# A change to a kernel

A Trainium2 kernel in Tile for eight cores. Each change is traced through the code before it is run; then its result is given, and at the end why.

## The inputs

From the reference program:

~~~python
kernel_name = 'mk_seq_postln_d1_jaxref_r8_1ad984'
~~~

The reference program's inputs, by name, type and shape, before any split over the cores:

~~~text
L0_attn_x: bfloat16 [8, 512, 256]
L0_attn_Wq: bfloat16 [256, 256]
L0_attn_Wk: bfloat16 [64, 256]
L0_attn_Wv: bfloat16 [64, 256]
L0_attn_Wo: bfloat16 [256, 256]
L0_ffn_w_gate: bfloat16 [256, 1024]
L0_ffn_w_up: bfloat16 [256, 1024]
L0_ffn_w_down: bfloat16 [1024, 256]
~~~

## The kernel

This version passes the check below.

~~~python
import numpy as np
import ml_dtypes
import concourse.bass as bass
import concourse.tile as tile
from concourse import mybir
BF = mybir.dt.bfloat16
F32 = mybir.dt.float32
A = mybir.AluOpType
F = mybir.ActivationFunctionType
SCALE = 8.0 ** -0.5
EPS = 1e-5
S_MAX = 76.0
NQM = 3
S, D, H, G = 512, 256, 32, 8
SETS = [(0, 0), (0, 1), (0, 2), (1, 0), (1, 1), (1, 2), (2, 0), (2, 1)]
DUM = (10, 4, 24, 4, 0, 0, 10)
BLOCKS = [(0, 128), (128, 128), (256, 128), (384, 128)]
def input_shard_spec():
    return {"L0_attn_x": (("core_a", "core_b", "hbm"), None, None)}
def _consts():
    ident = np.eye(128, dtype=np.float32)
    pq = np.zeros((128, 256), np.float32)
    for i in range(3):
        for r in range(4):
            for d in range(8):
                rho, col = 32 * i + 8 * r + d, 32 * r + 8 * i + d
                pq[rho, col] = 1.0
                e, sgn = (d - 4, 1.0) if d >= 4 else (d + 4, -1.0)
                pq[32 * i + 8 * r + e, 128 + col] = sgn
    pkv = np.zeros((128, 192), np.float32)
    for g in range(G):
        for d in range(8):
            c = 8 * g + d
            pkv[c, c] = 1.0
            e, sgn = (d - 4, 1.0) if d >= 4 else (d + 4, -1.0)
            pkv[8 * g + e, 64 + c] = sgn
            pkv[64 + c, 128 + c] = 1.0
    sel = np.zeros((128, 8, 128), np.float32)
    ones = np.zeros((128, 24), np.float32)
    par_of = (np.arange(128) // 32) % 2
    ones[:, 16] = par_of == 0
    ones[:, 17] = par_of == 1
    for s, (t, i) in enumerate(SETS):
        for r in range(4):
            for d in range(8):
                sel[8 * s + d, s, 32 * r + 8 * i + d] = 1.0
                sel[64 + 8 * s + d, s, 32 * r + 8 * i + d] = 1.0
            ones[32 * r + 24 + i, 2 * s + r % 2] = 1.0
            ones[32 * r + 27 + i, 2 * s + r % 2] = 1.0
    ksel = np.zeros((128, 8), np.float32)
    for c in range(128):
        ksel[c, c % 64 // 8] = 1.0 / (8.0 * S_MAX ** 2)
    blk = np.kron(np.eye(16), np.ones((8, 8))).astype(np.float32)
    inv = 1.0 / 10000.0 ** (np.arange(0, 8, 2, dtype=np.float32) / 8)
    fr = np.einsum("i,j->ij", np.arange(S, dtype=np.float32), inv.astype(np.float32))
    emb = np.concatenate([fr, fr], -1)
    cos = np.tile(np.cos(emb).T, (16, 1))
    sin = np.tile(np.sin(emb).T, (16, 1))
    kcs = np.concatenate([cos[:64], sin[64:]], 0)
    return ident, pq, pkv, ones, cos, sin, kcs, sel, ksel, blk
def kernel(tc, ins, outs):
    nc = tc.nc
    out = outs[0]
    x = ins["L0_attn_x"]
    ident, pq, pkv, ones, cos, sin, kcs, sel, ksel, blk = _consts()
    bf = ml_dtypes.bfloat16
    cat = lambda *ps: np.ascontiguousarray(np.concatenate(ps, 1))
    c_a = nc.inline_tensor(cat(ident, pkv, ksel).astype(bf), name="c_a")
    c_b = nc.inline_tensor(cat(kcs).astype(bf), name="c_b")
    c_c = nc.inline_tensor(cat(pq, cos[:, :128], sin[:, :128], sel[:, 0, :], blk).astype(bf), name="c_c")
    c_d = nc.inline_tensor(cat(cos[:, 128:], sin[:, 128:]).astype(bf), name="c_d")
    c_e = nc.inline_tensor(cat(sel[:, 1:].reshape(128, 896)).astype(bf), name="c_e")
    c_f = nc.inline_tensor(np.ascontiguousarray(ones), name="c_f")
    import contextlib
    with contextlib.ExitStack() as es:
        cp = es.enter_context(tc.tile_pool(name="const", bufs=1))
        wp = es.enter_context(tc.tile_pool(name="work", bufs=2))
        pp = es.enter_context(tc.tile_pool(name="probs", bufs=4))
        psS = es.enter_context(tc.tile_pool(name="psS", bufs=2, space=bass.MemoryType.PSUM))
        psM = es.enter_context(tc.tile_pool(name="psM", bufs=4, space=bass.MemoryType.PSUM))
        ms = contextlib.ExitStack()
        ms.enter_context(tc.manual_schedule(engines={mybir.EngineType.PE, mybir.EngineType.Activation, mybir.EngineType.DVE, mybir.EngineType.Pool}))
        ca = cp.tile([128, 328], BF, name="ca")
        kcst = cp.tile([128, S], BF, name="kcst")
        cc_ = cp.tile([128, 768], BF, name="cc_")
        trig = cp.tile([128, 2, 384], BF, name="trig")
        ce = cp.tile([128, 896], BF, name="ce")
        selt = ce[:, 0:896].rearrange("p (a s) -> p a s", a=7)
        onesf = cp.tile([128, 24], F32, name="onesf")
        xs = cp.tile([128, 4, D], BF, name="xs")
        wq = cp.tile([96, 3, D], BF, name="wq")
        wkv = cp.tile([128, D], BF, name="wkv")
        wo = cp.tile([128, 2, D], BF, name="wo")
        wg = cp.tile([128, 2, 1024], BF, name="wg")
        wu = cp.tile([128, 2, 1024], BF, name="wu")
        wd = cp.tile([128, 2, 4, D], BF, name="wd")
        xv = x[0, :, :].rearrange("(t p) d -> p t d", p=128)
        nc.scalar.dma_start(out=ca[:], in_=c_a[:, :])
        nc.sync.dma_start(out=wkv[:64, :], in_=ins["L0_attn_Wk"][:, :])
        nc.sync.dma_start(out=wkv[64:, :], in_=ins["L0_attn_Wv"][:, :])
        nc.scalar.dma_start(out=xs[:, 0:2, :], in_=xv[:, 0:2, :])
        nc.sync.dma_start(out=xs[:, 2:4, :], in_=xv[:, 2:4, :])
        nc.scalar.dma_start(out=kcst[:], in_=c_b[:, :])
        nc.sync.dma_start(out=wq[:, 0:2, :], in_=ins["L0_attn_Wq"][0:192, :].rearrange("(t p) d -> p t d", p=96))
        nc.sync.dma_start(out=cc_[:], in_=c_c[:, :])
        nc.sync.dma_start(out=onesf[:], in_=c_f[:, :])
        nc.sync.dma_start(out=wq[:64, 2, :], in_=ins["L0_attn_Wq"][192:256, :])
        nc.sync.dma_start(out=ce[:], in_=c_e[:, :])
        nc.sync.dma_start(out=trig[:], in_=c_d[:, :].rearrange("p (a s) -> p a s", a=2))
        nc.sync.dma_start(out=wo[:], in_=ins["L0_attn_Wo"][:, :].rearrange("(t p) d -> p t d", p=128))
        nc.sync.dma_start(out=wg[:], in_=ins["L0_ffn_w_gate"][:, :].rearrange("(t p) i -> p t i", p=128))
        nc.sync.dma_start(out=wu[:], in_=ins["L0_ffn_w_up"][:, :].rearrange("(t p) i -> p t i", p=128))
        nc.sync.dma_start(out=wd[:], in_=ins["L0_ffn_w_down"][:, :].rearrange("(h j r) n -> j h r n", h=2, r=4))
        idt = ca[:, 0:128]
        pkvt = ca[:, 128:320]
        pqt = cc_[:, 0:256]
        trig0 = cc_[:, 256:512].rearrange("p (a s) -> p a s", a=2)
        sel0 = cc_[:, 512:640]
        blkt = cc_[:, 640:768]
        kselt = ca[:, 320:328]
        zero = cp.tile([128, 512], BF, name="zero")
        nc.vector.memset(zero[:], 0.0)
        mhalf = cp.tile([128, 1], F32, name="mhalf")
        nc.gpsimd.memset(mhalf[:], -0.5)
        id2 = cp.tile([128, 128], BF, name="id2")
        nc.gpsimd.tensor_scalar(id2[:], idt, 2.0, None, op0=A.mult)
        xT = cp.tile([128, 2, S], BF, name="xT")
        wqT = cp.tile([128, 3, 2, 256], BF, name="wqT")
        wkvT = cp.tile([128, 2, 192], BF, name="wkvT")
        woT = cp.tile([128, 2, D], BF, name="woT")
        QT = cp.tile([128, 3, S], BF, name="QT")
        KR = cp.tile([128, S], BF, name="KR")
        KF = cp.tile([128, 8, S], BF, name="KF")
        KPa = cp.tile([128, 9, 2, S], BF, name="KPa")
        KP = [[KPa[:, i, j, :] for j in range(2)] for i in range(8)]
        V = cp.tile([128, 4, G + 1, 9], BF, name="V")
        nc.gpsimd.memset(V[:, :, 0:G, 8:9], 1.0)
        sqk = cp.tile([128, S], BF, name="sqk")
        km = cp.tile([128, 1], BF, name="km")
        kr = cp.tile([128, 1], F32, name="kr")
        cl = cp.tile([128, 1], F32, name="cl")
        qm = cp.tile([128, NQM], F32, name="qm")
        fl = cp.tile([128, NQM], BF, name="fl")
        sqa = cp.tile([128, 128], BF, name="sqa")
        QG = cp.tile([128, 3, 128], BF, name="QG")
        QG1 = cp.tile([128, 128], BF, name="QG1")
        fli = cp.tile([1, 1], mybir.dt.int32, name="fli")
        onesb = cp.tile([128, 1], BF, name="onesb")
        nc.gpsimd.memset(onesb[:], 1.0)
        tiny = cp.tile([128, 1], BF, name="tiny")
        nc.gpsimd.memset(tiny[:], 1e-20)
        work = [0.0]
        def mm(o_, l_, r_, start, stop):
            nc.tensor.matmul(o_, l_, r_, start=start, stop=stop)
            n = 1
            for k in r_.shape[1:]:
                n *= k
            work[0] += n * l_.shape[0] / 128.0
        def tr(o_, i_, id_):
            nc.tensor.transpose(o_, i_, id_)
            work[0] += i_.shape[1] * i_.shape[0] / 128.0
        def warm(dst, n):
            if n <= 0:
                return
            nc.tensor.matmul(dst, zero[:, 0:128], zero[:, 0:n], start=True, stop=True)
            work[0] += n
        du = psM.tile([128, 512], F32, name="du", tag="om")
        for _ in range(6):
            warm(du[:], 512)
        pkw = psM.tile([128, 2, 192], F32, name="pkw", tag="om")
        for kt in range(2):
            mm(pkw[:, kt, :], wkv[:, kt * 128:(kt + 1) * 128], pkvt, True, True)
        nc.vector.tensor_copy(wkvT[:], pkw[:])
        pt = [psM.tile([128, 2, 256], BF, name="ptx", tag="om") for _ in range(2)]
        for hf in range(2):
            for tt in range(2):
                for kt in range(2):
                    tr(pt[hf][:, kt, tt * 128:(tt + 1) * 128], xs[:, 2 * hf + tt, kt * 128:(kt + 1) * 128], idt)
        nc.vector.tensor_copy(xT[:, :, 0:256], pt[0][:])
        nc.scalar.copy(xT[:, :, 256:512], pt[1][:])
        scA = psS.tile([128, 1024], F32, name="sc", tag="sc")
        scB = psS.tile([128, 1024], F32, name="sc", tag="sc")
        def wq_t(t, dst):
            n = 96 if t < 2 else 64
            for kt in range(2):
                mm(dst[:, kt * 256:(kt + 1) * 256], wq[:n, t, kt * 128:(kt + 1) * 128], pqt[:n, :], True, True)
        def q_mm(t, c0, cn, da, dr):
            for o_, lo in ((da, 0), (dr, 128)):
                for kt in range(2):
                    mm(o_, wqT[:, t, kt, lo:lo + 128], xT[:, kt, c0:c0 + cn], kt == 0, kt == 1)
        def q_rope(dst, pa, pr, shape, cos_, sin_, between=lambda: None):
            ta = wp.tile([128, 384], BF, name="ta")
            tb = wp.tile([128, 384], BF, name="tb")
            n = 1
            for k in shape:
                n *= k
            va, vb = ta[:, 0:n], tb[:, 0:n]
            if len(shape) == 2:
                va, vb = (v.rearrange("p (t q) -> p t q", t=shape[0]) for v in (va, vb))
            nc.vector.tensor_tensor(va, pa, cos_, op=A.mult)
            nc.vector.tensor_tensor(vb, pr, sin_, op=A.mult)
            between()
            nc.vector.tensor_tensor(dst, va, vb, op=A.add)
        pka = psM.tile([128, 512], F32, name="pka", tag="om")
        for hf in range(2):
            for kt in range(2):
                mm(pka[:, hf * 256:(hf + 1) * 256], wkvT[:, kt, 0:128], xT[:, kt, hf * 256:(hf + 1) * 256], kt == 0, kt == 1)
        for hf in range(2):
            cs = slice(hf * 256, (hf + 1) * 256)
            nc.vector.tensor_tensor(KR[:, cs], pka[:, cs], kcst[:, cs], op=A.mult)
        for hf in range(2):
            cs = slice(hf * 256, (hf + 1) * 256)
            nc.vector.tensor_tensor(sqk[:, cs], KR[:, cs], KR[:, cs], op=A.mult)
        wq_t(0, scA[:, 0:512])
        nc.scalar.copy(wqT[:, 0].rearrange("p k c -> p (k c)"), scA[:, 0:512])
        w1 = psM.tile([128, 512], F32, name="w1", tag="om")
        w2 = psM.tile([128, 512], F32, name="w2", tag="om")
        wq_t(1, w1[:])
        nc.scalar.copy(wqT[:, 1].rearrange("p k c -> p (k c)"), w1[:])
        pk = psM.tile([128, 512], F32, name="pk", tag="om")
        kmp = psM.tile([128, 512], F32, name="kmp", tag="om")
        mm(pk[:], sel0, KR[:], True, True)
        q_mm(0, 0, 128, scB[:, 0:128], scB[:, 128:256])
        mm(kmp[:, 127:128], idt, tiny[:], True, True)
        for kt in range(4):
            mm(kmp[:, 8 * kt:8 * kt + 8], sqk[:, kt * 128:(kt + 1) * 128], kselt, True, True)
        nc.vector.tensor_reduce(km[:], kmp[:, 0:32], axis=mybir.AxisListType.X, op=A.max)
        wq_t(2, w2[:])
        mm(kmp[:, 128:256], km[:, 0:1].to_broadcast([128, 128]), idt, True, True)
        nc.scalar.activation(sqa[:], scB[:, 0:128], F.Square)
        nc.scalar.activation(KP[0][0], pk[:], F.Identity, scale=onesf[:, 16:17], bias=onesf[:, 0:1])
        nc.scalar.activation(KP[0][1], pk[:], F.Identity, scale=onesf[:, 17:18], bias=onesf[:, 1:2])
        mm(kmp[:, 256:384], blkt, sqa[:], True, True)
        q_rope(QT[:, 0, 0:128], scB[:, 0:128], scB[:, 128:256], (128,), trig0[:, 0, :], trig0[:, 1, :],
               lambda: nc.vector.tensor_reduce(kr[:], kmp[:, 127:256], axis=mybir.AxisListType.X, op=A.max))
        nc.vector.reciprocal(cl[:], kr[:])
        def gate(dst, n2, src):
            nc.vector.scalar_tensor_tensor(dst, n2, cl[:], src, op0=A.is_le, op1=A.mult)
        def qmax(k, n2):
            nc.vector.tensor_reduce(qm[:, k:k + 1], n2, axis=mybir.AxisListType.X, op=A.max)
        gate(QG[:, 0, :], kmp[:, 256:384], QT[:, 0, 0:128])
        nc.vector.tensor_copy(wqT[:, 2].rearrange("p k c -> p (k c)"), w2[:])
        qmax(0, kmp[:, 256:384])
        for _ in range(3):
            warm(scA[:, 512:1024], 512)
        sqs = [cp.tile([128, 384], BF, name="sqs%d" % t) for t in range(3)]
        def n2_tile():
            return psM.tile([128, 384], F32, name="n2", tag="om")
        def norms_b():
            n2 = n2_tile()
            qv = QT[:, 1:3, 0:128]
            nc.vector.tensor_tensor(sqs[2][:, 0:256].rearrange("p (t q) -> p t q", t=2), qv, qv, op=A.mult)
            yield
            mm(n2[:, 0:256], blkt, sqs[2][:, 0:256], True, True)
            gate(QG[:, 1:3, :], n2[:, 0:256].rearrange("p (t q) -> p t q", t=2), qv)
            qmax(1, n2[:, 0:256])
        def square(t):
            nc.vector.tensor_tensor(sqs[t][:], QT[:, t, 128:512], QT[:, t, 128:512], op=A.mult)
        def norm_first():
            yield
            n2 = n2_tile()
            mm(n2[:, 0:128], blkt, sqs[0][:, 0:128], True, True)
            gate(QG1[:], n2[:, 0:128], QT[:, 0, 128:256])
            square(1)
            nc.gpsimd.tensor_tensor(sqs[1][:], sqs[1][:], sqs[0][:], op=A.add)
        def norm_last():
            yield
            n2 = n2_tile()
            mm(n2[:], blkt, sqs[1][:], True, False)
            mm(n2[:], blkt, sqs[2][:], False, True)
            qmax(2, n2[:])
            nc.vector.tensor_scalar(fl[:], qm[:], cl[:], None, op0=A.is_gt)
            mids.append(any_flag())
        def any_flag():
            yield
            ct = psM.tile([1, NQM], F32, name="ct", tag="om")
            mm(ct[:], onesb[:], fl[:], True, True)
            nc.vector.tensor_reduce(fli[:], ct[:], axis=mybir.AxisListType.X, op=A.max)
        def start(g):
            next(g)
            mids.append(g)
        def setup_rest():
            def kp_set(s, tag, engs):
                pk = psM.tile([128, 512], F32, name="pk", tag="om")
                mm(pk[:], selt[:, s - 1, :], KR[:], True, True)
                nc.vector.tensor_copy(KF[:, s, :], pk[:])
                for par in range(2):
                    engs[par].tensor_scalar(KP[s][par], KF[:, s, :], onesf[:, 16 + par:17 + par], onesf[:, 2 * s + par:2 * s + par + 1], op0=A.mult, op1=A.add)
            kp_set(1, "u", (nc.vector, nc.gpsimd))
            pv = psM.tile([128, 4, 64], F32, name="pv", tag="om")
            for kt in range(4):
                for k2 in range(2):
                    mm(pv[:, kt, :], xT[:, k2, kt * 128:(kt + 1) * 128], wkvT[:, k2, 128:192], k2 == 0, k2 == 1)
            nc.vector.tensor_copy(V[:, :, 0:G, 0:8], pv[:].rearrange("p k (g d) -> p k g d", g=G))
            yield
            kp_set(2, "om", (nc.gpsimd, nc.gpsimd))
            yield
            pa = psM.tile([128, 4, 128], F32, name="pa", tag="om")
            for t in (1, 2):
                q_mm(t, 0, 128, pa[:, t - 1, :], pa[:, t + 1, :])
            q_rope(QT[:, 1:3, 0:128], pa[:, 0:2, :], pa[:, 2:4, :], (2, 128), *(trig0[:, k:k + 1, :].to_broadcast([128, 2, 128]) for k in range(2)))
            nb = norms_b()
            next(nb)
            yield
            kp_set(3, "om", (nc.gpsimd, nc.gpsimd))
            yield
            tag = ["g", "u"]
            next(nb, None)
            for step in (4, "q0", 5, 6, "q1", 7, "q2"):
                if isinstance(step, int):
                    kp_set(step, "om", (nc.vector if step == 6 else nc.gpsimd, nc.gpsimd))
                    if step == 6:
                        square(0)
                    elif step == 7:
                        start(norm_first())
                else:
                    t = int(step[1])
                    pa = psM.tile([128, 384], F32, name="pa", tag="om")
                    pr = psM.tile([128, 384], F32, name="pr", tag="om")
                    for o_, lo in ((pa, 0), (pr, 128)):
                        for kt in range(2):
                            mm(o_[:], wqT[:, t, kt, lo:lo + 128], xT[:, kt, 128:512], kt == 0, kt == 1)
                        if lo == 0:
                            yield
                    q_rope(QT[:, t, 128:512], pa[:], pr[:], (384,), trig[:, 0, :], trig[:, 1, :])
                    if t == 2:
                        square(2)
                        mids.append(norm_last())
                yield
            pt = psM.tile([128, 2, D], BF, name="pto", tag="om")
            for kt in range(2):
                for ot in range(2):
                    tr(pt[:, kt, ot * 128:(ot + 1) * 128], wo[:, ot, kt * 128:(kt + 1) * 128], idt)
            nc.vector.tensor_copy(woT[:], pt[:])
        def qsrc(chunk, t, p, b0, bn):
            if chunk < 16:
                return QG[p:p + 64, t, :]
            if chunk <= GATE + 1:
                return QG1[p:p + 64, :]
            return QT[p:p + 64, t, b0:b0 + bn]
        def scores(chunk, pad):
            bi, b0, bn, heads, last = chunks[chunk]
            sc = psS.tile([128, 1024], F32, name="sc", tag="sc")
            if pad > 0:
                warm(sc[:, 0:pad], pad)
            fill_scores(sc, heads, lambda t, p: qsrc(chunk, t, p, b0, bn))
            return sc
        def fill_scores(sc, heads, q_of):
            scv = sc[:].rearrange("p (b k q) -> p b k q", b=2, k=4)
            s, r = divmod(heads[0], 4)
            for kt in range(4):
                for b in range(2):
                    p = 64 * b
                    mm(scv[:, b, kt, :], KP[s][r][p:p + 64, kt * 128:(kt + 1) * 128], q_of(SETS[s][0], p), True, True)
        def exp(sc):
            pr = pp.tile([128, 1024], BF, name="pr")
            nc.scalar.activation(pr[:], sc[:], F.Exp, scale=SCALE)
            return pr[:].rearrange("p (b k n) -> p b k n", b=2, k=4)
        def av(o, pr, heads, bn):
            for b in range(2):
                h = heads[0] + 2 * b
                for kt in range(4):
                    mm(o[:, h if bn == 128 else h // 2, :], pr[:, b, kt, :], V[:, kt, h // 4, :], kt == 0, kt == 3)
        def ln_stats(y, n, eps, between=lambda: None):
            st = wp.tile([128, 6], F32, name="st")
            mv = wp.tile([128, 2], F32, name="mv")
            ve = wp.tile([128, 1], F32, name="ve")
            rs = wp.tile([128, 1], F32, name="rs")
            nc.vector.bn_stats(st[:n, :], y)
            between()
            nc.vector.bn_aggr(mv[:n, :], st[:n, :])
            between()
            nc.vector.tensor_scalar(ve[:n, :], mv[:n, 1:2], eps, None, op0=A.add)
            nc.gpsimd.tensor_tensor(rs[:n, :], ve[:n, :], mhalf[:n, :], op=A.pow)
            return mv, rs
        def ln_apply(dst, y, n, mr):
            nc.vector.tensor_scalar(dst, y, mr[0][:n, 0:1], mr[1][:n, :], op0=A.subtract, op1=A.mult)
        def act_apply(dst, y, n, mr):
            nm = wp.tile([128, 1], F32, name="nm")
            nc.gpsimd.tensor_scalar(nm[:n, :], mr[0][:n, 0:1], mr[1][:n, :], -1.0, op0=A.mult, op1=A.mult)
            nc.scalar.activation(dst, y, F.Identity, scale=mr[1][:n, :], bias=nm[:n, :])
        ffn_done = [0]
        tail = [False]
        fill = [lambda: None]
        def post(bi, o):
            b0 = BLOCKS[bi][0]
            def gap(n=1):
                for _ in range(n):
                    yield
            rd = wp.tile([128, H], F32, name="rd")
            on = wp.tile([128, 256], BF, name="on")
            nc.vector.reciprocal(rd[:], o[:, 0:H, 8])
            nc.vector.tensor_tensor(on[:].rearrange("p (h d) -> p h d", d=8), o[:, 0:H, 0:8], rd[:].unsqueeze(2).to_broadcast([128, H, 8]), op=A.mult)
            yield
            yield from gap(2 if bi else 1)
            pt = psM.tile([128, 2, 128], BF, name="pt2", tag="om")
            for kt in range(2):
                tr(pt[:, kt, :], on[:, kt * 128:(kt + 1) * 128], idt)
            oT = wp.tile([128, 2, 128], BF, name="oT")
            nc.vector.tensor_copy(oT[:], pt[:])
            yield from gap()
            pw = psM.tile([128, D], F32, name="pwo", tag="om")
            for kt in range(2):
                mm(pw[:, kt * 128:(kt + 1) * 128], xT[:, kt, b0:b0 + 128], idt, kt == 0, False)
            for kt in range(2):
                mm(pw[:], oT[:, kt, :], woT[:, kt, :], False, kt == 1)
            x1 = wp.tile([128, D], BF, name="x1", bufs=3)
            mr = ln_stats(pw[:], 128, EPS)
            yield
            ln_apply(x1[:], pw[:], 128, mr)
            yield from gap(2)
            pt = psM.tile([128, 2, 128], BF, name="pt3", tag="om")
            for kt in range(2):
                tr(pt[:, kt, :], x1[:, kt * 128:(kt + 1) * 128], idt)
            x1T = wp.tile([128, 2, 128], BF, name="x1T")
            nc.vector.tensor_copy(x1T[:], pt[:])
            yield
            while ffn_done[0] < bi:
                yield
            hs = []
            for hf in range(2):
                pg = psM.tile([128, 512], F32, name="pg", tag="om")
                pgv = pg[:].rearrange("p (r q) -> p r q", r=4)
                for r0 in (0, 2):
                    gate_up(pgv, wg, [(hf, r0), (hf, r0 + 1)], r0, x1T, 0, 128)
                    yield
                th = wp.tile([128, 512], F32, name="th")
                nc.scalar.activation(th[:], pg[:], F.Tanh, scale=0.5)
                pu = psM.tile([128, 512], F32, name="pu", tag="om")
                puv = pu[:].rearrange("p (r q) -> p r q", r=4)
                gate_up(puv, wu, [(hf, 0), (hf, 1)], 0, x1T, 0, 128)
                yield
                gate_up(puv, wu, [(hf, 2), (hf, 3)], 2, x1T, 0, 128)
                if hf == 1 and tail[0]:
                    yield
                g1 = wp.tile([128, 512], F32, name="g1")
                h = wp.tile([128, 512], F32, name="h", bufs=4)
                a = wp.tile([128, 512], F32, name="a", bufs=4)
                nc.vector.scalar_tensor_tensor(g1[:], th[:], 1.0, pg[:], op0=A.add, op1=A.mult)
                if hf == 1 and tail[0]:
                    yield
                nc.vector.tensor_tensor(h[:], g1[:], pu[:], op=A.mult)
                if hf == 1 and tail[0]:
                    yield
                if hf == 1 and tail[0]:
                    nc.scalar.activation(a[:], h[:], F.Abs)
                else:
                    absolute(a, h)
                if hf == 1:
                    ffn_done[0] += 1
                yield
                hh = wp.tile([128, 1, 4, 128], BF, name="hh", tag="hh", bufs=3)
                for _ in sparsify(hh, h, a, 1, 128, nc.gpsimd):
                    if hf == 1 and tail[0]:
                        yield
                hs.append(hh)
            yield
            pd = psM.tile([128, D], F32, name="pd", tag="om")
            for kt in range(2):
                mm(pd[:, kt * 128:(kt + 1) * 128], x1T[:, kt, :], id2[:], kt == 0, False)
            for hf in range(2):
                for r in range(4):
                    mm(pd[:], hs[hf][:, 0, r, :], wd[:, hf, r, :], False, hf == 1 and r == 3)
                    if r == 1:
                        yield
                if hf == 0:
                    yield from gap(3 if not tail[0] else 1)
            ob = cp.tile([128, D], BF, name="ob%d" % bi)
            mr = ln_stats(pd[:], 128, 4 * EPS, fill[0])
            yield
            if tail[0]:
                act_apply(ob[:], pd[:], 128, mr)
            else:
                ln_apply(ob[:], pd[:], 128, mr)
            yield
            send(bi, ob, b0, 128)
        def absolute(a, h):
            i32 = mybir.dt.int32
            nc.vector.tensor_scalar(a[:].bitcast(i32), h[:].bitcast(i32), 0x7FFFFFFF, None, op0=A.bitwise_and)
        def gate_up(dst, w, tiles, k0, x1T, q0, qn):
            for k, (hf, r) in enumerate(tiles):
                for kt in range(2):
                    mm(dst[:, k0 + k, :], w[:, kt, bass.ds(hf * 512 + r, 128, step=4)], x1T[:, kt, q0:q0 + qn], kt == 0, kt == 1)
        def sparsify(hh, h, a, g, n, eng):
            av_ = a[:].rearrange("p (g u v q) -> p g u v q", g=g, u=2, v=2)
            mx = wp.tile([128, 256], F32, name="mx")
            mn = wp.tile([128, 256], F32, name="mn")
            mxv, mnv = (t[:].rearrange("p (g u q) -> p g u q", g=g, u=2) for t in (mx, mn))
            lo = wp.tile([128, 128], F32, name="lo")
            hi = wp.tile([128, 128], F32, name="hi")
            th2 = wp.tile([128, 128], F32, name="th2")
            lov, hiv = (t[:].rearrange("p (g q) -> p g q", g=g) for t in (lo, hi))
            mk = wp.tile([128, g, 4, n], BF, name="mk", tag="mk")
            a4, h4 = (t[:].rearrange("p (g r q) -> p g r q", g=g, r=4) for t in (a, h))
            thb = th2[:].rearrange("p (g q) -> p g q", g=g).unsqueeze(2).to_broadcast([128, g, 4, n])
            nc.vector.tensor_tensor(mxv, av_[:, :, :, 0, :], av_[:, :, :, 1, :], op=A.max)
            yield
            nc.vector.tensor_tensor(mnv, av_[:, :, :, 0, :], av_[:, :, :, 1, :], op=A.min)
            yield
            nc.vector.tensor_tensor(lov, mxv[:, :, 0], mxv[:, :, 1], op=A.min)
            yield
            nc.vector.tensor_tensor(hiv, mnv[:, :, 0], mnv[:, :, 1], op=A.max)
            yield
            nc.vector.tensor_tensor(th2[:], lo[:], hi[:], op=A.max)
            yield
            nc.vector.tensor_tensor(mk[:], a4, thb, op=A.is_ge)
            yield
            if eng is None:
                for k in range(g):
                    nc.vector.tensor_tensor(hh[:, k], mk[:, k], h4[:, k], op=A.mult)
            else:
                for k in range(g):
                    eng.tensor_tensor(hh[:, k], mk[:, k], h4[:, k], op=A.mult)
        def send(i, ob, t0, n):
            ev = every[i]
            coll.remote_dma_broadcast_einops(ev[:], ob[:], remote_sem=coll.sems[i], repeat="R p f -> S p R f")
            coll.wait_inc(coll.sems[i], 16, acquire=[ev[:]])
            nc.sync.dma_start(out=out[:, t0:t0 + n, :].rearrange("r p f -> p r f"), in_=ev[:])
        x1T3 = cp.tile([128, 2, 128], BF, name="x1T3")
        oT3 = cp.tile([128, 2, 128], BF, name="oT3")
        on3 = cp.tile([128, 256], BF, name="on3")
        rd3 = cp.tile([128, H], F32, name="rd3")
        pw3 = []
        def normalize(o, k):
            hs = slice(16 * k, 16 * k + 16)
            nc.vector.reciprocal(rd3[:, hs], o[:, hs, 8])
            nc.vector.tensor_tensor(on3[:, 128 * k:128 * k + 128].rearrange("p (h d) -> p h d", d=8), o[:, hs, 0:8],
                                    rd3[:, hs].unsqueeze(2).to_broadcast([128, 16, 8]), op=A.mult)
        def early_last(b0, o):
            normalize(o, 0)
            yield
            yield
            yield
            pt = psM.tile([128, 128], BF, name="pt2", tag="om")
            tr(pt[:], on3[:, 0:128], idt)
            nc.vector.tensor_copy(oT3[:, 0, :], pt[:])
            yield
            yield
            pw = psM.tile([128, D], F32, name="pwo", tag="om")
            for kt in range(2):
                mm(pw[:, kt * 128:(kt + 1) * 128], xT[:, kt, b0:b0 + 128], idt, kt == 0, False)
            mm(pw[:], oT3[:, 0, :], woT[:, 0, :], False, False)
            pw3.append(pw)
        def last_block(b0, o, s2):
            dz = psS.tile([128, 1024], F32, name="dz", tag="sc")
            pt = psS.tile([128, 4, 128], BF, name="ptl", tag="sc")
            ptb = psM.tile([128, 128], BF, name="ptb", tag="om")
            def dummy(n, dst=None, w=128):
                for _ in range(n):
                    warm((dz if dst is None else dst)[:, 0:w], w)
            normalize(o, 1)
            dummy(DUM[0])
            tr(pt[:, 0, :], on3[:, 128:256], idt)
            nc.scalar.copy(oT3[:, 1, :], pt[:, 0, :])
            sw = wp.tile([128, 1], F32, name="sw")
            nc.scalar.activation(sw[:], mhalf[:], F.Silu)
            s2()
            dummy(DUM[1])
            pw = pw3[0]
            mm(pw[:], oT3[:, 1, :], woT[:, 1, :], False, True)
            mr = ln_stats(pw[:], 128, EPS)
            s2(2)
            dummy(DUM[2])
            x1 = wp.tile([128, D], BF, name="x1", bufs=3)
            for kt in range(2):
                cs = slice(kt * 128, kt * 128 + 128)
                ln_apply(x1[:, cs], pw[:, cs], 128, mr)
                px = (pt[:, 1, :], ptb[:])[kt]
                tr(px, x1[:, cs], idt)
                nc.scalar.copy(x1T3[:, kt, :], px)
            dummy(DUM[3])
            s2(7)
            gts = [psS.tile([128, 512], F32, name="gt", tag="sc") for _ in range(2)]
            uts = [psM.tile([128, 512], F32, name="ut", tag="om") for _ in range(2)]
            ths = [wp.tile([128, 512], F32, name="th") for _ in range(2)]
            def project(dst, w, tk):
                for kt in range(2):
                    for k in range(8):
                        hf, r = divmod(k, 4)
                        mm(dst[:, 64 * k:64 * k + 64], w[:, kt, bass.ds(hf * 512 + r, 128, step=4)],
                           x1T3[:, kt, 64 * tk:64 * tk + 64], kt == 0 and k == 0, kt == 1 and k == 7)
            for tk in range(2):
                project(gts[tk], wg, tk)
                nc.scalar.activation(ths[tk][:], gts[tk][:], F.Silu)
            for tk in range(2):
                project(uts[tk], wu, tk)
            s2(2)
            has, hhs = [], []
            for tk in range(2):
                h = wp.tile([128, 512], F32, name="h", bufs=4)
                a = wp.tile([128, 512], F32, name="a", bufs=4)
                nc.vector.scalar_tensor_tensor(h[:], ths[tk][:], 2.0, uts[tk][:], op0=A.mult, op1=A.mult)
                nc.scalar.activation(a[:], h[:], F.Abs)
                has.append((h, a))
                hhs.append(wp.tile([128, 2, 4, 64], BF, name="hh", tag="hh", bufs=3))
            du = psM.tile([128, 512], F32, name="dut", tag="om")
            sps = [sparsify(hhs[0], *has[0], 2, 64, nc.gpsimd), sparsify(hhs[1], *has[1], 2, 64, None)]
            def take(k, n=1):
                for _ in range(n):
                    next(sps[k], None)
            dummy(1, du, 512)
            take(0, 2)
            fill[0] = lambda: take(0)
            s2(2)
            dummy(DUM[6], du, 512)
            take(1)
            take(0)
            take(1)
            s2()
            take(0)
            s2()
            take(0)
            take(1, 5)
            for tk in range(2):
                q0 = 64 * tk
                pd = psM.tile([128, D], F32, name="pd", tag="om")
                for kt in range(2):
                    mm(pd[:64, kt * 128:(kt + 1) * 128], x1T3[:, kt, q0:q0 + 64], id2[:], kt == 0, False)
                dummy(DUM[4 + tk], du, 256)
                for hf in range(2):
                    for r in range(4):
                        mm(pd[:64, :], hhs[tk][:, hf, r, :], wd[:, hf, r, :], False, hf == 1 and r == 3)
                ob = cp.tile([64, D], BF, name="ob%d" % (3 + tk))
                mr = ln_stats(pd[:64, :], 64, 4 * EPS)
                if tk == 0:
                    act_apply(ob[:], pd[:64, :], 64, mr)
                    ob_a = ob
                else:
                    send(3, ob_a, b0, 64)
                    ln_apply(ob[:], pd[:64, :], 64, mr)
                    send(4, ob, b0 + 64, 64)
        every = [cp.tile([n, 8, D], BF, name="every%d" % i) for i, n in enumerate((128, 128, 128, 64, 64))]
        coll = es.enter_context(tc.collective(replica_groups=[list(range(8))], shared_outs=[e[:] for e in every], sems=5))
        chunks = []
        for bi, (b0, bn) in enumerate(BLOCKS):
            if bn == 128:
                hl = [[4 * s + par, 4 * s + par + 2] for s in range(8) for par in range(2)]
            else:
                hl = [[4 * s + r for r in range(4)] for s in range(8)]
            for heads in hl:
                chunks.append((bi, b0, bn, heads, heads is hl[-1]))
        def exact_block():
            nc.gpsimd.memset(KPa[:, 8], 0.0)
            nc.gpsimd.memset(V[:, :, G, :], 0.0)
            M = cp.tile([128, 4, 32], BF, name="M")
            Kx = cp.tile([128, 3, 2, S], BF, name="Kx")
            Qx = cp.tile([128, 128], BF, name="Qx")
            mx = cp.tile([128, 12], F32, name="mxq")
            lo = cp.tile([128, 12], F32, name="loq")
            nc.gpsimd.memset(M[:], 0.0)
            sc = psS.tile([128, 1024], F32, name="sc", tag="sc")
            hi_v = M[:, :, 24:27]
            lo_v = M[:, :, 27:30]
            with tc.For_i(0, 4) as qb:
                with tc.For_i(0, 3) as t:
                    nc.vector.tensor_copy(Kx[:], KPa[:, bass.ds(t * 3, 3), :, :])
                    nc.vector.tensor_copy(Qx[:], QT[:, bass.ds(t, 1), bass.ds(qb * 128, 128)].squeeze(1))
                    for r in range(4):
                        p = 64 * (r // 2)
                        for i in range(3):
                            d = sc[:, i % 2 * 512:i % 2 * 512 + 512]
                            nc.tensor.matmul(d, Qx[p:p + 64, :], Kx[p:p + 64, i, r % 2, :], start=True, stop=True)
                            nc.vector.tensor_reduce(mx[:, 3 * r + i:3 * r + i + 1], d, axis=mybir.AxisListType.X, op=A.max)
                    mv = mx[:].rearrange("p (r i) -> p r i", r=4)
                    nc.vector.tensor_scalar(hi_v, mv, -1.0, None, op0=A.mult)
                    nc.vector.tensor_tensor(lo[:].rearrange("p (r i) -> p r i", r=4), mv, hi_v, op=A.add)
                    nc.vector.tensor_scalar(lo_v, lo[:].rearrange("p (r i) -> p r i", r=4), -1.0, None, op0=A.mult)
                    pm = psM.tile([128, 128], BF, name="pm", tag="om")
                    nc.tensor.transpose(pm[:], M[:].rearrange("p r c -> p (r c)"), idt)
                    qd = QT[:, bass.ds(t, 1), bass.ds(qb * 128, 128)].squeeze(1)
                    nc.vector.tensor_tensor(qd, Qx[:], pm[:], op=A.add)
            o = os_[0]
            with tc.For_i(0, 3) as t:
                nc.vector.tensor_copy(Qx[:], QT[:, bass.ds(t, 1), 0:128].squeeze(1))
                with tc.For_i(0, 3) as i:
                    nc.vector.tensor_copy(Kx[:, 0, :, :], KPa[:, bass.ds(t * 3 + i, 1), :, :].squeeze(1))
                    for par in range(2):
                        scv = sc[:].rearrange("p (b k q) -> p b k q", b=2, k=4)
                        for kt in range(4):
                            for b in range(2):
                                p = 64 * b
                                nc.tensor.matmul(scv[:, b, kt, :], Kx[p:p + 64, 0, par, kt * 128:(kt + 1) * 128], Qx[p:p + 64, :], start=True, stop=True)
                        pr = cp.tile([128, 2, 4, 128], BF, name="prx%d" % par)
                        nc.scalar.activation(pr[:].rearrange("p b k q -> p (b k q)"), sc[:], F.Exp, scale=SCALE)
                        for b in range(2):
                            for kt in range(4):
                                nc.tensor.matmul(o[:, bass.ds(t * 12 + i * 4 + (par + 2 * b), 1), :].squeeze(1), pr[:, b, kt, :],
                                                 V[:, kt, bass.ds(t * 3 + i, 1), :].squeeze(1), start=kt == 0, stop=kt == 3)
            for c in (GATE - 2, GATE - 1, GATE, GATE + 1):
                bi, b0, bn, heads, last = chunks[c]
                dst = sc if c <= GATE else ahead[0]
                fill_scores(dst, heads, lambda t, p: QT[p:p + 64, t, b0:b0 + bn])
                if c <= GATE:
                    nc.scalar.activation(prs[c].rearrange("p b k n -> p (b k n)"), sc[:], F.Exp, scale=SCALE)
        LAG = 2
        GATE = 18
        os_, prs, ahead = {}, {}, []
        active, mids = [setup_rest()], []
        def advance():
            run(active)
        def run(gens):
            for g in reversed(list(gens)):
                if next(g, "end") == "end":
                    gens.remove(g)
        def do_av(c):
            bi, b0, bn, heads, last = chunks[c]
            if bi not in os_:
                os_[bi] = psM.tile([128, H + 4, 9], F32, name="o", tag="om")
            av(os_[bi], prs.pop(c), heads, bn)
            if last and 0 < bi < 3:
                active.append(post(bi, os_[bi]))
        for c, (bi, b0, bn, heads, last) in enumerate(chunks):
            pad = 0 if c in (0, GATE - 1, GATE + 2) else int(min(512, max(0, (1050 if c < 13 else 1250 if c < 22 else 1100) - work[0])))
            work[0] = -pad
            if c == GATE:
                v = nc.values_load(fli[0:1, 0:1], min_val=0, max_val=384)
            prs[c] = exp(ahead.pop() if c == GATE + 1 else scores(c, pad))
            if c == GATE:
                dum = psM.tile([128, 512], F32, name="dum", tag="om")
                warm(dum[:], 512)
                ahead.append(scores(c + 1, 0))
                warm(dum[:], 512)
                with tc.If(v > 0, preferred_fallthrough_block=False):
                    exact_block()
                active.append(post(0, os_[0]))
            run(mids)
            if c >= LAG:
                do_av(c - LAG)
            if c == 57:
                active.append(early_last(b0, os_[3]))
            if c < len(chunks) - 1:
                advance()
        tail[0] = True
        assert len(active) == 1
        p2 = active[0]
        def s2(n=1):
            for _ in range(n):
                next(p2, None)
        s2()
        do_av(62)
        s2()
        do_av(63)
        last_block(BLOCKS[3][0], os_[3], s2)
        assert next(p2, "end") == "end"
        ms.close()
~~~

## The check

Each version is built for the chip and then run in the instruction-level simulator with its race detector on. The run must end, and the outputs must be finite and agree with the reference within bounds. A version can fail by a data race, a semaphore race, a deadlock, NaN or inf, wrong values, a read of memory that it has not written, or a refusal by the build. The simulator fills memory that was never written with NaN and refuses most reads of bytes that still belong to an earlier tile. Tile gives a tile its slot at its first write; tiles of one tag take their slots in the order in which the code first writes them, while other ready work may be reordered; a deadlock over slots is found when the kernel is built.

## Change 1, to the kernel above

~~~diff
--- before.py
+++ after.py
@@ -77,7 +77,7 @@
         wp = es.enter_context(tc.tile_pool(name="work", bufs=2))
         pp = es.enter_context(tc.tile_pool(name="probs", bufs=4))
         psS = es.enter_context(tc.tile_pool(name="psS", bufs=2, space=bass.MemoryType.PSUM))
-        psM = es.enter_context(tc.tile_pool(name="psM", bufs=4, space=bass.MemoryType.PSUM))
+        psM = es.enter_context(tc.tile_pool(name="psM", bufs=3, space=bass.MemoryType.PSUM))
         ms = contextlib.ExitStack()
         ms.enter_context(tc.manual_schedule(engines={mybir.EngineType.PE, mybir.EngineType.Activation, mybir.EngineType.DVE, mybir.EngineType.Pool}))
         ca = cp.tile([128, 328], BF, name="ca")
~~~

### Trace

1. The diff has one hunk. `psM` goes from `bufs=4` to `bufs=3`. Every `psM` tile carries `tag="om"`, so that one tag now has three PSUM slots. No shape, index or semaphore line changes.

2. Space: an `om` slot is one 2 KiB bank and an `sc` slot (128×1024 F32) is two. The total was 2·2+4=8 banks and is now 7. Space closes. What remains is how many `om` tiles are live in issue order, since `manual_schedule(engines={PE, Activation, DVE, Pool})` names the four compute engines. Its implementation is not printed; it is taken as keeping the written order on each of them.

3. Does setup ever need four? `du`, `pkw`, both `pt` and `pka` are each consumed by copies or multiplies issued before a fourth live tile is written. `w1` is copied by `nc.scalar.copy(wqT[:, 1]...)` before `pk`. Then `pk`, `kmp` and `w2` are live together at `wq_t(2, w2[:])`: exactly three. `w2` gets its slot there, not at `tile()`. Setup closes at three.

4. Chunks 0 to 17: `os_[0]` is first written at c=2 and held. `setup_rest` adds `pa` and `pr` in the q steps (c=5/6, 9/10, 12/13), giving three. Does a mid's `n2` fall between them? `norm_first` is started at c=11 and writes `n2` at c=12, before that chunk's `advance()` writes `pa`. `norm_last` writes at c=15 and `ct` comes at c=17. No fourth tile.

5. c=18: `dum` has its last write before the `If`. Inside, `pm` sits beside `os_[0]`. Then `os_[1]` is written and `post(0)` reads `os_[0]` out in its first step. Three at most.

6. `post(0)` starts at c=18: pt2 c=20, pwo c=21, pt3 c=24, pg c=25, pu c=27, g1 c=28, second half through c=32, pd c=34, last read of pd c=40. `post(1)` starts at c=33, one trip longer: pt2 c=36, pwo c=37, pt3 c=40, pg c=41. With `os_[2]` from c=34 the peak is os, pd and one of pt2/pwo/pt3. `while ffn_done[0] < bi` keeps the pg/pu pairs apart. Three again, so the middle blocks fit without a spare.

7. Last block: `post(2)` is appended at c=49 (chunk 47 is last), and its first step reads `os_[2]` out; `os_[3]` is first written at c=50. Steps of `post(2)`: normalise c=49, gaps c=50 and 51, pt2 c=52, pwo c=53, x1 c=54, gap c=55, pt3 c=56, pg first half c=57, second half c=58, `th` and the first half of pu c=59, rest of pu and `g1` c=60. `ffn_done` is 2 since c=48, so nothing delays pg.

8. `early_last` is appended at c=57. Its first step is `normalize(o, 0)`, and its three yields end c=57, 58 and 59. At c=60 it reaches `tr(pt[:], on3[:, 0:128], idt)`, the first write of a new `om` tile. Which generator goes first at c=60? `run` uses `reversed(list(gens))` and the list is [post(2), early_last], so `early_last` is issued first.

9. Live tiles at that transpose: `os_[3]` (`do_av` still writes heads until chunk 63), `pg` (read by the `g1` line, not yet issued) and `pu` (half written, read by the `h` line). All three slots are held. The PE waits at the transpose, with pu's remaining matmuls behind it. On DVE, `nc.vector.tensor_copy(oT3[:, 0, :], pt[:])` comes before `g1`, and it needs the transpose. `pg` is freed only after `g1`. The cycle is: transpose → slot → `g1` → DVE order → copy → transpose. With four slots the transpose would take the spare bank.

10. Another place: `early_last` writes `pwo` at c=62 and holds it to `last_block`. After the loop, `s2()` writes the second-half `pu` with `os_[3]`, `pwo` and `pg` live, again a fourth, ahead of `do_av(62)`.

11. Weighing: no slot is reused without its release, so neither a race nor stale data arises. The fault met first is the slot cycle at c=60, fixed by the written order on PE and DVE, with a second shortage after c=63. The forecast is a deadlock over `om` slots, found at build. The remaining doubt is whether unseen scheduling could move `g1` ahead of the copy.

Verdict before the run: it deadlocks (chance of passing: 4 in 100).

### Result

The version deadlocked.

~~~text
concourse.bass_interp.DeadlockException: Deadlock detected!
Tile pt2_2056 (needed by I-2057, InstMatmult from kernel.py::160) is waiting for a slot of tag 'om' of pool 'psM' (bufs=3); all of that tag's slots are held by o_1782, pg_1977, pu_2031.
If the tiles on a line above must be live at the same time, raise bufs= for their tag or give some of them another tag.
Core 0, ins I-2058, InstTensorCopy from kernel.py::536 deadlocked waiting for instruction I-2057, InstMatmult from kernel.py::160 to complete in instruction I-2058
Core 0, ins I-2059, InstMatmult from kernel.py::154 deadlocked waiting for instruction I-2057, InstMatmult from kernel.py::160 to start in instruction I-2059
Core 0, ins I-2060, InstMatmult from kernel.py::154 deadlocked waiting for instruction I-2059, InstMatmult from kernel.py::154 to start in instruction I-2060
Core 0, ins I-2061, InstMatmult from kernel.py::154 deadlocked waiting for instruction I-2060, InstMatmult from kernel.py::154 to start in instruction I-2061
Core 0, ins I-2066, InstTensorScalarPtr from kernel.py::439 deadlocked waiting for instruction I-2058, InstTensorCopy from kernel.py::536 to start in instruction I-2066
Core 0, ins I-2067, InstTensorTensor from kernel.py::442 deadlocked waiting for instruction I-2060, InstMatmult from kernel.py::154 to complete in instruction I-2067
Core 0, ins I-2067, InstTensorTensor from kernel.py::442 deadlocked waiting for instruction I-2062, InstMatmult from kernel.py::154 to complete in instruction I-2067
Core 0, ins I-2067, InstTensorTensor from kernel.py::442 deadlocked waiting for instruction I-2
~~~

## Trying a fix

Step 9 found it: `pt2_2056`, written by I-2057, is the `early_last` transpose; `o_1782`, `pg_1977` and `pu_2031` are the three holders, and I-2058 is the `oT3` copy ahead of `g1`, I-2066. Step 10's `pwo` needs the same cure: no early `om` tile.

~~~diff
--- before.py
+++ after.py
@@ -521,5 +521,4 @@
         on3 = cp.tile([128, 256], BF, name="on3")
         rd3 = cp.tile([128, H], F32, name="rd3")
-        pw3 = []
         def normalize(o, k):
             hs = slice(16 * k, 16 * k + 16)
@@ -530,16 +529,4 @@
             normalize(o, 0)
             yield
-            yield
-            yield
-            pt = psM.tile([128, 128], BF, name="pt2", tag="om")
-            tr(pt[:], on3[:, 0:128], idt)
-            nc.vector.tensor_copy(oT3[:, 0, :], pt[:])
-            yield
-            yield
-            pw = psM.tile([128, D], F32, name="pwo", tag="om")
-            for kt in range(2):
-                mm(pw[:, kt * 128:(kt + 1) * 128], xT[:, kt, b0:b0 + 128], idt, kt == 0, False)
-            mm(pw[:], oT3[:, 0, :], woT[:, 0, :], False, False)
-            pw3.append(pw)
         def last_block(b0, o, s2):
             dz = psS.tile([128, 1024], F32, name="dz", tag="sc")
@@ -551,5 +538,7 @@
             normalize(o, 1)
             dummy(DUM[0])
+            tr(pt[:, 2, :], on3[:, 0:128], idt)
             tr(pt[:, 0, :], on3[:, 128:256], idt)
+            nc.scalar.copy(oT3[:, 0, :], pt[:, 2, :])
             nc.scalar.copy(oT3[:, 1, :], pt[:, 0, :])
             sw = wp.tile([128, 1], F32, name="sw")
@@ -557,6 +546,9 @@
             s2()
             dummy(DUM[1])
-            pw = pw3[0]
-            mm(pw[:], oT3[:, 1, :], woT[:, 1, :], False, True)
+            pw = psM.tile([128, D], F32, name="pwo", tag="om")
+            for kt in range(2):
+                mm(pw[:, kt * 128:(kt + 1) * 128], xT[:, kt, b0:b0 + 128], idt, kt == 0, False)
+            for kt in range(2):
+                mm(pw[:], oT3[:, kt, :], woT[:, kt, :], False, kt == 1)
             mr = ln_stats(pw[:], 128, EPS)
             s2(2)
~~~

The early transpose moves to an unused quarter of `ptl`, and `pwo` is first written after `normalize(o, 1)` and `g1` have released `os_[3]` and `pg`. The loop then peaks at three `om` tiles. In the tail, the two `ut` and `post(2)`'s `pd` make three, and `du` follows the `h` lines. Space stays at seven banks. The remaining risk is a miscounted lifetime in the tail. Chance of passing: 90 in 100.

The patched version passed the check.

The run confirms that the kernel passes with three `om` slots; the patched version was not run on a chip. The patch cures the slot cycle and keeps `bufs=3`, with seven banks used. It gives up the overlap of the first-half transpose and the first `pwo` matmuls with the last chunks. Both shortages, step 9's and step 10's, are mended together, so neither half is proven alone. The code shows no further place to mend.

## Why change 1 failed

The rule is one slot per live tile of a tag, with issue order kept on each engine: the read that frees a slot must not be issued behind the write that needs one. It comes from the message's slot line and the `manual_schedule` line. Before the change, the fourth `om` slot was free for the `early_last` transpose, so the copy behind it could finish and `g1` could run.

On a chip. The build stops while the instructions are being ordered, so no program exists and nothing reaches a chip.

The trace in hindsight. The forecast was right, and step 9 decided it. The count in step 7 holds. One detail of step 3 is false: `du` is not consumed by a copy or a multiply, since only `warm` writes it and nothing reads it; its slot is free after its last write, so the count of three stands. The result settles the doubt of step 11. Step 2 took the unprinted `manual_schedule` as keeping the written order, and the waits bear that out for these instructions. The second shortage in step 10 was never reached by a run: the failing version stopped before it, and the patched version, with three slots, no longer writes `pwo` inside the loop.

To carry over. When a change lowers `bufs` of a shared PSUM tag under a fixed issue order, count the live tiles at each first write across interleaved generators, and ask whether the read that frees a slot is issued behind the write that needs one.
